# A change to a kernel

A Trainium2 kernel in raw Bass. Each change is traced through the code before it is run; then its result is given, and at the end why.

## The inputs

From the reference program:

~~~python
kernel_name = 'mk_xattn_seq_d1_seqx_r2_fdf5a8'
~~~

The reference program's inputs, by name, type and shape:

~~~text
x: float32 [2, 2048, 512]
ctx_1024: float32 [2, 77, 512]
mask_BxSxS2_bk0: bool [2, 2048, 77]
L0_xattn_qn_w: float32 [512]
L0_xattn_qn_b: float32 [512]
L0_xattn_cn_w: float32 [512]
L0_xattn_cn_b: float32 [512]
L0_xattn_n2_w: float32 [512]
L0_xattn_n2_b: float32 [512]
L0_xattn_q_w: float32 [512, 512]
L0_xattn_kv_w: float32 [512, 1024]
L0_xattn_proj_w: float32 [512, 512]
L0_xattn_proj_b: float32 [512]
L0_xattn_fc1_w: float32 [512, 2048]
L0_xattn_fc1_b: float32 [2048]
L0_xattn_fc2_w: float32 [2048, 512]
L0_xattn_fc2_b: float32 [512]
~~~

## The kernel

This version passes the check below. Parts that the changes do not touch are left out, as marked.

~~~python
import concourse.bass as bass
from concourse import mybir
F32 = mybir.dt.float32
F32R = mybir.dt.float32r
U8 = mybir.dt.uint8
ALU = mybir.AluOpType
ACT = mybir.ActivationFunctionType
AX = mybir.AxisListType
P = 128
EPS = 1e-5
FLT_MAX = 3.4028234663852886e38
HI, LO = 0, 1
PRODUCTS = ((HI, HI), (LO, HI), (HI, LO))
class Unit:
    def __init__(self, q, u):
        self.q, self.u = q, u
    def plus(self, d):
        return Unit(self.q + (self.u + d) // 2, (self.u + d) % 2)
# ... lines 19 to 22 left out
        self.sem, self.per, self.start = nc.alloc_semaphore(name), per, start
    def after(self, unit, i):
        return unit.q * (2 * self.per) + (unit.u * self.per + self.start + i + 1)
    def wait(self, eng, unit, i):
        value = self.after(unit, i)
        if isinstance(value, int) and value <= self.start:
            return
        eng.wait_ge(self.sem, value)
def build_block(nc, x, ctx, mask, qn_w, qn_b, cn_w, cn_b, n2_w, n2_b, q_w, kv_w, proj_w, proj_b,
                fc1_w, fc1_b, fc2_w, fc2_b, out):
    B, N, C = x.shape
    M = ctx.shape[1]
    HID = fc1_w.shape[1]
    H = 16
    D = C // H
    SCALE = D ** -0.5
    KT = C // P
    HG = P // D
    GM = HG * M
    UT = 2
# ... lines 43 to 47 left out
    NC = len(CHUNKS[0])
# ... lines 49 to 73 left out
    ident = at("ident", [P, P], F32)
    cols = at("cols", [P, 40], F32)
    qbias = at("qbias", [P, KT], F32)
    mhalf = at("mhalf", [P, 4], F32)
    wscale = at("wscale", [P, KT], F32)
    region1 = top[0]
    wq = [at(f"wq{s}", [P, KT, C], F32R) for s in "hl"]
# ... lines 81 to 84 left out
    wp = [at(f"wp{s}", [P, KT, C], F32R) for s in "hl"]
    vbd = at("vbd", [P, B, 2, KT * NC, P], F32R)
    S = at("S", [P, 2, UT, H * M], F32)
# ... lines 88 to 90 left out
    projb = at("projb", [P, C], F32)
# ... lines 92 to 99 left out
    qraw = at("qraw", [P, KT, C], F32)
    praw = at("praw", [P, KT, C], F32)
    cx = at("cx", [P, B, C], F32)
    cxT = at("cxT", [P, KT, B, M], F32)
    vtok = at("vtok", [P, B, 2, C], F32R)
    rows = at("rows", [40, P], F32)
    cbn = at("cbn", [P, B, 6], F32)
    cmv = at("cmv", [P, B, 2], F32)
    cve = at("cve", [P, B], F32)
    crs = at("crs", [P, B], F32)
# ... lines 110 to 126 left out
    nmax = at("nmax", [P, 2, UT, H], F32)
    esum = at("esum", [P, 2, UT, H], F32)
    rsum = at("rsum", [P, 2, UT, H], F32)
# ... lines 130 to 139 left out
    hT = [hT_0, hT_1]
    QNW, QNB, CNW, CNB, N2W, N2B, F1B = (4 * i for i in range(7))
    bank = [nc.alloc_psum_tensor(f"bank{i}", [P, 512], F32) for i in range(8)]
    bA, bS, bT, bV = bank[0:2], bank[2:4], bank[4:6], bank[6:8]
    bC, bF, bX = [bank[i] for i in (2, 3, 6, 7)], bank[0:2], bank[4]
    def sem(name):
        return nc.alloc_semaphore(name)
    d_rows, d_ctx, d_kw, d_vw, d_qw, d_pw, d_projb = (sem(f"d_{n}") for n in
                                                      ("rows", "ctx", "kw", "vw", "qw", "pw", "projb"))
    d_vbd = [sem("d_vbd0"), sem("d_vbd1")]
    d_x = [sem("d_x0"), sem("d_x1")]
    d_mask = [sem("d_mask0"), sem("d_mask1")]
    d_x2st = sem("d_x2st")
    p_ident, p_half, p_zero, p_crs = (sem(f"p_{n}") for n in ("ident", "half", "zero", "crs"))
    t_cols, v_cols, v_cve, v_ctx, t_ctxT, v_ctxT = (sem(n) for n in
                                                    ("t_cols", "v_cols", "v_cve", "v_ctx", "t_ctxT", "v_ctxT"))
    t_keys, a_keys, v_keys, t_vals, a_vals, v_vals = (sem(n) for n in
                                                      ("t_keys", "a_keys", "v_keys", "t_vals", "a_vals", "v_vals"))
# ... lines 158 to 163 stand in the diff
        return Count(nc, name, per, start)
    t_scores = count("t_scores", UT * KT)
    v_scores = count("v_scores", UT * KT, 2)
    v_max = count("v_max", UT)
    p_less = count("p_less", 1)
    a_exp = count("a_exp", UT)
    v_esum = count("v_esum", 1)
    v_rsum = count("v_rsum", UT)
    p_prob = count("p_prob", UT)
# ... lines 173 to 186 left out
    v_bn, v_mv, v_veps = count("v_bn", UT), count("v_mv", UT), count("v_veps", 1)
# ... lines 188 to 207 left out
    def f32(ap):
        return ap.bitcast(F32)
# ... lines 210 to 213 left out
    def static(n):
        return Unit(n // 2, n % 2)
    LOOP = (0, NU - 6)
    NORM2 = {NU - 6 + t: t for t in range(ST)}
    SPLIT = {NU - 2: (0, 1), NU - 1: (2, 3)}
# ... lines 219 to 225 stand in the diff
        for n in range(LOOP[1], NU):
            step(static(n), back=True, scores=n + 1 < NU, front=n + 2 < NU, norm=n + 3 < NU,
                 norm2=NORM2.get(n), split=SPLIT.get(n, ()))
    NORMS = [5 + 2 * t for t in range(ST)]
    assert NORMS[-1] + 2 < JT
    def blocks(eng, step):
        step(static(0), first=True)
# ... lines 233 to 260 left out
    def load_row(eng, i):
        v = (qn_w, qn_b, cn_w, cn_b, n2_w, n2_b, fc1_b)[i]
        eng.dma_start(rows[4 * i:4 * i + v.shape[0] // P, :], v.rearrange("(k p) -> k p", p=P)).then_inc(d_rows, 16)
    def sync_program(sp):
        def load_x(n):
            sp.dma_start(xr[:, bass.ds(n.slot(), 1), :, :],
                         x_v[n.u][:, bass.ds(n.q, 1), :, :]).then_inc(d_x[n.u], 16)
# ... lines 268 to 284 stand in the diff
            load_mask(static(n))
        sp.wait_ge(p_zero, 2)
        for b in range(B):
            sp.wait_ge(v_vals, b + 1)
            for odd, n, h, r0, r1 in PLACES:
                chunk0, head0 = START[CHUNKS[odd][n]], odd * GM + h * M
                sp.dma_start(
# ... lines 292 to 295 left out
        def step(k, more=True):
            v_res.wait(sp, k, UT - 1)
            sp.dma_start(x2_units[k.u][:, bass.ds(k.q, 1), :, :],
                         xr[:, bass.ds(k.slot(), 1), :, :]).then_inc(d_x2st, 16)
            if more:
                sp.wait_ge(d_x2st, k.q * 32 + (k.u * 16 + 16))
                load_x(k.plus(4))
                load_mask(k.plus(4))
        units(0, NU - 8, sp, step)
        def load_w1(j):
            if j >= 2:
                sp.wait_ge(v_w1, j - 1)
            sp.dma_start(w1raw[:, j % 2, :, :], fc1_v[j]).then_inc(d_w1[j % 2], 16)
        def load_w2(j):
            if j >= 2:
                sp.wait_ge(v_w2, j - 1)
            sp.dma_start(w2raw[:, j % 2, :], fc2_v[j]).then_inc(d_w2[j % 2], 16)
# ... lines 313 to 330 left out
        t_proj.wait(sp, last_unit, UT - 1)
        sp.wait_ge(d_x2st, 16 * NU)
# ... lines 333 to 346 left out
        for t in range(ST):
            v_out.wait(sp, static(NS - 1), t)
            sp.dma_start(out_blocks[:, NS - 1, t, :], x2[(NS - 1) % 2][:, t, :]).then_inc(d_out, 16)
        sp.wait_ge(d_out, 16 * (NS - 1 + ST))
    def gpsimd_program(pool):
        pool.memset(mhalf[:, :], -0.5).then_inc(p_half, 1)
        pool.memset(ident[:, :], 0.0).then_inc(p_ident, 1)
        pool.wait_ge(p_ident, 1)
        pool.affine_select(out=ident[:, :], in_=ident[:, :], compare_op=ALU.not_equal, fill=1.0, base=0,
                           pattern=[[-1, P]], channel_multiplier=1).then_inc(p_ident, 1)
# ... lines 357 to 366 stand in the diff
        def negative(n):
            pool.tensor_scalar(negm[:, n.u, :, :], mask_in[:, n.u, :, :], -FLT_MAX, 1.0, ALU.mult,
                               ALU.mult).then_inc(p_neg.sem, 1)
        def step(k, back=False, scores=False, front=False, norm=False, prep=None,
                 norm2=None, split=()):
# ... lines 372 to 413 stand in the diff
        def h_bias(n, t):
            if isinstance(n.q, int) and n.q == 0 and n.u == 0 and t == 0:
                pool.wait_ge(d_fc2b, 16)
            v_hhat.wait(pool, n, t)
            v = x2[n.u][:, t, :]
            pool.tensor_tensor(v, v, fc2b[:, :], ALU.add).then_inc(p_fc2b.sem, 1)
        pipeline(pool, step)
        def step2(s, first=False, last=False):
            for j in range(JT):
                if not last and j in NORMS:
                    h_rstd(s.plus(1), NORMS.index(j))
                    h_bias(s.plus(1), NORMS.index(j))
        blocks(pool, step2)
# ... lines 427 to 434 stand in the diff
            act.wait_ge(t_keys, 1)
            act.wait_ge(v_zero, 2)
# ... lines 437 to 457 stand in the diff
            b, s, f = k, k.plus(1), k.plus(2)
            def x_hi(t):
                t_xT.wait(act, f, t)
                t_q.wait(act, f.plus(-1), UT - 1)
                act.activation(xT[HI][:, :, t * P:(t + 1) * P], bA[t][:, :].rearrange("p (k n) -> p k n", k=KT),
                               ACT.Copy).then_inc(a_xT.sem, 1)
            def q_hi(h):
                t_q.wait(act, f, h)
                for m in (2 * h, 2 * h + 1):
                    i = act.activation(qT[HI][:, m, :], bA[h][:, (m % 2) * UN:(m % 2 + 1) * UN], ACT.Identity,
                                       bias=qbias[:, m:m + 1])
                i.then_inc(a_q.sem, 1)
            def prob_hi(g_):
                for t in range(UT):
                    i = g_ * UT + t
                    if i == 0:
                        t_av.wait(act, b.plus(-1), KT - 1)
# ... lines 475 to 478 left out
                    act.activation(PT[HI][:, slots, t * P:(t + 1) * P],
                                   bT[i % 2][:, 0:n * P].rearrange("p (c n) -> p c n", c=n),
                                   ACT.Copy).then_inc(a_probT.sem, 1)
            def av_hi(g_):
                if g_ == 0:
                    t_proj.wait(act, b.plus(-1), UT - 1)
                t_av.wait(act, b, g_)
                act.activation(aT[HI][:, g_, :], bV[g_ % 2][:, 0:UN], ACT.Copy).then_inc(a_av.sem, 1)
            def exps(t, lo, hi):
                if lo == 0:
                    v_max.wait(act, s, t)
                for h in range(lo, hi):
                    v = S[:, s.u, t, h * M:(h + 1) * M]
                    i = act.activation(v, v, ACT.Exp, bias=nmax[:, s.u, t, h:h + 1],
                                       accum_out=esum[:, s.u, t, h:h + 1])
                if hi == H:
                    i.then_inc(a_exp.sem, 1)
            def exp_all(t):
# ... lines 497 to 509 stand in the diff
                prob_hi(0)
            if scores:
                exps(0, 0, 4)
            if back:
# ... lines 514 to 526 stand in the diff
                av_hi(0)
                prob_hi(2)
            if scores and prep is None:
                exps(0, 6, 10)
            if back:
# ... lines 532 to 539 left out
            if scores and prep is None:
                exps(0, 12, 14)
            if front:
                q_hi(1)
            if back:
                av_hi(3)
# ... lines 546 to 553 stand in the diff
            act.wait_ge(d_w1[j % 2], 16 * (j // 2) + 16)
            if j == 0:
                t_q.wait(act, last_unit, UT - 1)
            if j == W1_AHEAD:
                t_proj.wait(act, last_unit, UT - 1)
            act.activation(w1[:, j, HI, :, :], w1raw[:, j % 2, :, :], ACT.Copy).then_inc(a_w1, 1)
        def w2_hi(j):
# ... lines 561 to 563 left out
            act.activation(w2[:, j, HI, :], w2raw[:, j % 2, :], ACT.Copy).then_inc(a_w2, 1)
        def h_hi(n, t):
            t_hT.wait(act, n, t)
            for k in range(KT):
                v = h_bank(n, t)[:, k * P:(k + 1) * P]
                i = act.activation(v, v, ACT.Identity,
                                   bias=cols[:, N2B + k:N2B + k + 1], scale=cols[:, N2W + k:N2W + k + 1])
            i.then_inc(a_hy.sem, 1)
            a_hy.wait(act, n, t)
            act.activation(hT[n.u][HI][:, :, t * P:(t + 1) * P],
                           h_bank(n, t)[:, :].rearrange("p (k n) -> p k n", k=KT), ACT.Copy).then_inc(a_hT.sem, 1)
        pipeline(act, step)
        def step2(s, first=False, last=False):
# ... lines 577 to 579 left out
            for j in range(JT):
                t_fc1.wait(act, s, j)
                v_glo.wait(act, s, j - 1)
                act.activation(g[:, :], bF[j % 2][:, :], ACT.Gelu,
                               bias=cols[:, F1B + j:F1B + j + 1]).then_inc(a_gelu.sem, 1)
# ... lines 585 to 588 left out
                if not last and j - 1 in NORMS:
                    h_hi(s.plus(1), NORMS.index(j - 1))
        blocks(act, step2)
    def vector_program(dve):
        for c in counts1:
            dve.sem_inc(c.sem, c.start)
# ... lines 595 to 638 stand in the diff
        def values_lo(b):
            dve.wait_ge(a_vals, b + 1)
            dve.tensor_tensor(vtok[0:M, b, LO, :], bank[6 + b][0:M, :], f32(vtok[0:M, b, HI, :]),
                              ALU.subtract).then_inc(v_vals, 1)
        def proj_weights(tiles):
            dve.wait_ge(a_wp, 1)
            for k in tiles:
                dve.tensor_tensor(wp[LO][:, k, :], praw[:, k, :], f32(wp[HI][:, k, :]), ALU.subtract).then_inc(v_wp, 1)
        def step(k, back=False, scores=False, front=False, norm=False, prep=None,
                 norm2=None, split=()):
            b, s, f, n = k, k.plus(1), k.plus(2), k.plus(3)
            def masked(t, g_):
                i = t * KT + g_
                if i == 0:
                    p_neg.wait(dve, s, 0)
                    t_probT.wait(dve, s.plus(-2), KT * UT - 1)
                t_scores.wait(dve, s, i)
                dve.tensor_tensor(S[:, s.u, t, g_ * GM:(g_ + 1) * GM].rearrange("p (h m) -> p h m", h=HG),
                                  s_bank(i, prep)[:, 0:GM].rearrange("p (h m) -> p h m", h=HG),
                                  negm[:, s.u, t, :].unsqueeze(1).to_broadcast([P, HG, M]),
                                  ALU.add).then_inc(v_scores.sem, 1)
            def maximum(t):
                v_scores.wait(dve, s, (t + 1) * KT - 1)
                dve.tensor_reduce(nmax[:, s.u, t, :], S[:, s.u, t, :].rearrange("p (h m) -> p h m", h=H), AX.X,
                                  ALU.max, negate=True).then_inc(v_max.sem, 1)
            def x_lo(t):
                a_xT.wait(dve, f, t)
                v = slice(t * P, (t + 1) * P)
                dve.tensor_tensor(xT[LO][:, :, v], bA[t][:, :].rearrange("p (k n) -> p k n", k=KT),
                                  f32(xT[HI][:, :, v]), ALU.subtract).then_inc(v_xT.sem, 1)
            def q_lo(h):
                a_q.wait(dve, f, h)
                for m in (2 * h, 2 * h + 1):
                    i = dve.scalar_tensor_tensor(out=qT[LO][:, m, :], in0=bA[h][:, (m % 2) * UN:(m % 2 + 1) * UN],
                                                 scalar=qbias[:, m:m + 1], in1=f32(qT[HI][:, m, :]),
                                                 op0=ALU.add, op1=ALU.subtract)
                i.then_inc(v_q.sem, 1)
            def prob_lo(g_, tiles=range(UT)):
                for t in tiles:
# ... lines 678 to 680 left out
                    slots, n = new_slots(g_)
                    dve.tensor_tensor(PT[LO][:, slots, v], bT[i % 2][:, 0:n * P].rearrange("p (c n) -> p c n", c=n),
                                      f32(PT[HI][:, slots, v]), ALU.subtract).then_inc(v_probT.sem, 1)
            def av_lo(g_):
# ... lines 685 to 697 stand in the diff
            def stats():
                dve.wait_ge(d_x[n.u], n.q * 16 + 16)
                for t in range(UT):
                    dve.bn_stats(bnst[:, t, :], xr[:, bass.ds(n.slot(), 1), t, :]).then_inc(v_bn.sem, 1)
            def variance():
                for t in range(UT):
                    dve.bn_aggr(mv[:, t, :], bnst[:, t, :]).then_inc(v_mv.sem, 1)
                v_mv.wait(dve, n, UT - 1)
                dve.tensor_scalar(veps[:, :], mv[:, :, 1], EPS, None, ALU.add).then_inc(v_veps.sem, 1)
            def normed():
                p_rstd.wait(dve, n, 0)
                for t in range(UT):
                    t_xT.wait(dve, n.plus(-1), t)
                    dve.tensor_scalar(xhat[:, t:t + 1, :], xr[:, bass.ds(n.slot(), 1), t, :], mv[:, t, 0:1],
                                      rstd[:, t:t + 1], ALU.subtract, ALU.mult).then_inc(v_xhat.sem, 1)
            def residual(t):
                t_proj.wait(dve, b, t)
# ... lines 715 to 740 stand in the diff
            if back:
                prob_lo(0, (0,))
            if scores and prep is None:
                maximum(0)
            if norm2 is not None:
                v_hbn.wait(dve, static(0), norm2)
                h_variance(static(0), norm2)
# ... lines 748 to 754 left out
            if scores:
                masked(1, 2)
            if norm and prep is None:
                stats()
                v_bn.wait(dve, n, UT - 1)
            if scores:
# ... lines 761 to 787 stand in the diff
            if norm and prep is None:
                normed()
            if scores and prep is None:
                maximum(1)
            if norm2 is not None:
                h_normed(static(0), norm2)
            if back:
                av_lo(2)
            if split:
                w1_lo(split[1])
            if front:
                q_lo(1)
            if back:
# ... lines 801 to 809 stand in the diff
            if back:
                residual(0)
            if norm2 is not None:
                h_lo(static(0), norm2)
            if back:
                residual(1)
        def w1_lo(j):
            dve.wait_ge(a_w1, j + 1)
            dve.tensor_tensor(w1[:, j, LO, :, :], w1raw[:, j % 2, :, :], f32(w1[:, j, HI, :, :]),
                              ALU.subtract).then_inc(v_w1, 1)
        def w2_lo(j):
            dve.wait_ge(a_w2, j + 1)
            dve.tensor_tensor(w2[:, j, LO, :], w2raw[:, j % 2, :], f32(w2[:, j, HI, :]),
                              ALU.subtract).then_inc(v_w2, 1)
        def h_stats(n, t):
            if t == 0:
                dve.wait_ge(d_x2[n.u], n.q * 16 + 16)
            dve.bn_stats(hbn[:, :], x2[n.u][:, t, :]).then_inc(v_hbn.sem, 1)
        def h_variance(n, t):
            dve.bn_aggr(hmv[:, :], hbn[:, :]).then_inc(v_hmv.sem, 1)
            v_hmv.wait(dve, n, t)
            dve.tensor_scalar(hve[:, :], hmv[:, 1:2], EPS, None, ALU.add).then_inc(v_hve.sem, 1)
        def h_normed(n, t):
            p_hrs.wait(dve, n, t)
            t_hT.wait(dve, n, t - 1)
            dve.tensor_scalar(hhat[:, :], x2[n.u][:, t, :], hmv[:, 0:1], hrs[:, 0:1], ALU.subtract,
                              ALU.mult).then_inc(v_hhat.sem, 1)
        def h_lo(n, t):
            a_hT.wait(dve, n, t)
            v = slice(t * P, (t + 1) * P)
            dve.tensor_tensor(hT[n.u][LO][:, :, v], h_bank(n, t)[:, :].rearrange("p (k n) -> p k n", k=KT),
                              f32(hT[n.u][HI][:, :, v]), ALU.subtract).then_inc(v_hT.sem, 1)
        pipeline(dve, step)
        def step2(s, first=False, last=False):
            def output(n, t):
                t_fc2.wait(dve, n, (JT - 1) * ST + t)
                p_fc2b.wait(dve, n, t)
                dve.tensor_tensor(x2[n.u][:, t, :], bC[t][:, :], x2[n.u][:, t, :], ALU.add).then_inc(v_out.sem, 1)
            for j in range(JT):
                a_gelu.wait(dve, s, j)
                t_fc2.wait(dve, s, (j - 3) * ST - 1)
                dve.tensor_copy(gT[HI][j % 4][:, :], g[:, :]).then_inc(v_ghi.sem, 1)
                norming = not last and j in NORMS
                if norming:
                    h_stats(s.plus(1), NORMS.index(j))
                    v_hbn.wait(dve, s.plus(1), NORMS.index(j))
# ... lines 856 to 858 left out
                dve.tensor_tensor(gT[LO][j % 4][:, :], g[:, :], f32(gT[HI][j % 4][:, :]),
                                  ALU.subtract).then_inc(v_glo.sem, 1)
# ... lines 861 to 867 left out
                if not last and j - 2 in NORMS:
                    h_lo(s.plus(1), NORMS.index(j - 2))
                if norming:
                    h_variance(s.plus(1), NORMS.index(j))
                    h_normed(s.plus(1), NORMS.index(j))
            if last:
                for t in range(ST):
                    output(s, t)
# ... lines 876 to 894 stand in the diff
            pe.wait_ge(v_ctxT, 1)
            pe.wait_ge(a_ctxT, 1)
            pe.wait_ge(d_kw, 16)
            for g_ in range(KT):
                for k in range(KT):
                    i = pe.matmul(bank[4 + g_ // 2][:, (g_ % 2) * B * M:(g_ % 2 + 1) * B * M],
                                  kvw[:, k, g_ * P:(g_ + 1) * P], cxT[:, k, :, :].rearrange("p b m -> p (b m)"),
                                  start=(k == 0), stop=(k == KT - 1))
            i.then_inc(t_keys, 1)
        def values(b):
            pe.wait_ge(d_vw, 16)
            for k in range(KT):
                i = pe.matmul(bank[6 + b][0:M, :], cxT[:, k, b, :], kvw[:, k, C:2 * C],
                              start=(k == 0), stop=(k == KT - 1))
            i.then_inc(t_vals, 1)
        def step(k, back=False, scores=False, front=False, norm=False, prep=None,
                 norm2=None, split=()):
            b, s, f = k, k.plus(1), k.plus(2)
            def score(t, g_):
# ... lines 914 to 916 left out
                v_scores.wait(pe, s, i - (2 if prep is None else 4))
# ... lines 918 to 920 left out
                mm.then_inc(t_scores.sem, 1)
            def x_T(t):
                v_xhat.wait(pe, f, t)
                v_q.wait(pe, f.plus(-1), t)
                if t == 0 and norm2:
                    v_hT.wait(pe, static(0), norm2 - 1)
                for c in range(KT):
                    mm = pe.transpose(bA[t][:, c * P:(c + 1) * P], xhat[:, t, c * P:(c + 1) * P], ident[:, :])
                mm.then_inc(t_xT.sem, 1)
            def q(m):
                if m == 0:
                    v_xT.wait(pe, f, UT - 1)
                n = 0
                for c in range(KT):
                    for w, d in PRODUCTS:
                        mm = pe.matmul(bA[m // 2][:, (m % 2) * UN:(m % 2 + 1) * UN], wq[w][:, c, m * P:(m + 1) * P],
                                       xT[d][:, c, :], start=(n == 0), stop=(n == 3 * KT - 1))
                        n += 1
                if m % 2:
                    mm.then_inc(t_q.sem, 1)
            def prob_T1(g_, t):
                i = g_ * UT + t
                if g_ == 0:
                    p_prob.wait(pe, b, t)
# ... lines 945 to 952 left out
            def av(g_):
# ... lines 954 to 956 left out
                if g_ < 2:
                    v_res.wait(pe, b.plus(-1), g_)
# ... lines 959 to 967 left out
            def proj(t):
                n = 0
                for c in range(KT):
                    if t == 0 and c in (0, KT - 1):
                        v_av.wait(pe, b, KT - 2 + (c > 0))
                    for w, d in PRODUCTS:
                        mm = pe.matmul(bV[t][:, :], aT[d][:, c, t * P:(t + 1) * P], wp[w][:, c, :],
# ... lines 975 to 995 stand in the diff
                score(0, 0)
                score(0, 1)
            if front and prep is None:
                x_T(0)
                x_T(1)
            if back:
# ... lines 1002 to 1026 left out
            if front:
                q(2)
            if back:
                av(1)
                prob_T(3)
# ... lines 1032 to 1039 stand in the diff
                h_T(static(0), norm2)
            if back:
                proj(0)
                proj(1)
# ... lines 1044 to 1058 left out
        def h_T(n, t):
# ... lines 1060 to 1062 left out
            else:
                v_q.wait(pe, static(NU - 4 + t), 0)
# ... lines 1065 to 1119 left out
~~~

## The check

Each version is built for the chip and then run in the instruction-level simulator with its race detector on. The run must end, and the outputs must be finite and agree with the reference within bounds. A version can fail by a data race, a semaphore race, a deadlock, NaN or inf, wrong values, a read of memory that it has not written, or a refusal by the build. The simulator fills memory that was never written with NaN and refuses most reads of bytes that still belong to an earlier tile. The race detector takes semaphore waits and drains, with what follows from them, as order. Queue order serves between TensorE's matmuls and transposes, except in the row-tile case below; on another engine it does not order a compute instruction's write after an earlier compute instruction's read, whatever the distance. It also counts as data races, when nothing orders them, two engines on one PSUM bank and 32-partition quadrant, reads included; two matmuls from different row tiles of one tiling mode into one bank and quadrant; and two Pool instructions in which different Q7 cores both read or both write the same 16 partitions, the cores being counted from each operand's start partition. A wait on an engine's compute instruction covers its earlier compute instructions. Most reads of SBUF or PSUM bytes last written under another tensor's name are refused, padding included.

## Change 1, to the kernel above

~~~diff
--- before.py
+++ after.py
@@ -158,6 +158,8 @@
     t_qbias, v_qbias, v_wscale, a_wq, v_wq, a_wp, v_wp = (sem(n) for n in ("t_qbias", "v_qbias", "v_wscale", "a_wq",
                                                                            "v_wq", "a_wp", "v_wp"))
     a_ctxT = sem("a_ctxT")
+    d_qk = [sem(f"d_qw{k}") for k in range(KT)]
+    p_less0, v_esum0 = sem("p_less0"), sem("v_esum0")
     s_chain = sem("v_chain")
     v_zero = sem("v_zero")
     def count(name, per, start=0):
@@ -219,7 +221,7 @@
     W1_AHEAD = 4
     assert W1_AHEAD == sum(len(j) for j in SPLIT.values())
     def pipeline(eng, step):
-        step(static(-3), norm=True)
+        step(static(-3), norm=True, prep="rows")
         step(static(-2), front=True, norm=True, prep="q")
         step(static(-1), scores=True, front=True, norm=True, prep="scores")
         units(*LOOP, eng, lambda k: step(k, back=True, scores=True, front=True, norm=True))
@@ -268,17 +270,18 @@
         def load_mask(n):
             sp.dma_start(mask_in[:, n.u:n.u + 1, :, :],
                          mask_v[n.u][:, bass.ds(n.q, 1), :, :]).then_inc(d_mask[n.u], 16)
-        sp.dma_start(cx[0:M, :, :], ctx.rearrange("b m c -> m b c")).then_inc(d_ctx, 16)
+        load_x(static(0))
         for i in range(3):
             load_row(sp, i)
+        sp.dma_start(cx[0:M, :, :], ctx.rearrange("b m c -> m b c")).then_inc(d_ctx, 16)
         load_mask(static(0))
         load_mask(static(1))
-        load_x(static(0))
+        sp.wait_ge(d_kw, 16)
+        load_x(static(1))
+        sp.wait_ge(d_vw, 16)
+        load_x(static(2))
         sp.dma_start(projb[:, :], proj_b.rearrange("(a c) -> a c", a=1).to_broadcast([P, C])).then_inc(d_projb, 16)
-        sp.wait_ge(d_x[0], 16)
-        load_x(static(1))
-        load_x(static(2))
-        sp.wait_ge(d_x[1], 16)
+        sp.wait_ge(d_pw, 16)
         load_x(static(3))
         for n in (2, 3):
             p_neg.wait(sp, static(n - 2), 0)
@@ -357,10 +360,6 @@
         pool.wait_ge(p_half, 1)
         def power(dst, src, n):
             return pool.tensor_tensor(dst, src, mhalf[0:n, 0:src.shape[1]], ALU.pow)
-        pool.wait_ge(v_cve, 1)
-        power(crs[0:M, :], cve[0:M, :], M).then_inc(p_crs, 1)
-        for b in range(B):
-            pool.memset(f32(vbd[:, b, :, :, :]).rearrange("p a b c -> p (a b c)"), 0.0).then_inc(p_zero, 1)
         def may_negate(n):
             pool.wait_ge(d_mask[n.u], n.q * 16 + 16)
             v_scores.wait(pool, n.plus(-2), UT * KT - 1)
@@ -372,42 +371,65 @@
             def add_projb(t):
                 v = xr[:, bass.ds(k.slot(), 1), t, :]
                 pool.tensor_tensor(v, v, projb[:, :].unsqueeze(1), ALU.add).then_inc(p_projb.sem, 1)
-            if front:
-                may_negate(k.plus(2))
-            if back:
-                add_projb(0)
-            if front:
-                negative(k.plus(2))
-            if back:
-                add_projb(1)
             def x_rstd():
                 n = k.plus(3)
                 v_veps.wait(pool, n, 0)
                 v_xhat.wait(pool, n.plus(-1), UT - 1)
                 power(rstd[:, :], veps[:, :], P).then_inc(p_rstd.sem, 1)
+            def less_max(t):
+                n = k.plus(1)
+                v = S[:, n.u, t, :].rearrange("p (h m) -> p h m", h=H)
+                return pool.tensor_tensor(v, v, nmax[:, n.u, t, :].unsqueeze(2).to_broadcast([P, H, M]), ALU.add)
+            def probs(t):
+                n = k.plus(1)
+                v_rsum.wait(pool, n, t)
+                v = S[:, n.u, t, :].rearrange("p (h m) -> p h m", h=H)
+                pool.tensor_tensor(v, v, rsum[:, n.u, t, :].unsqueeze(2).to_broadcast([P, H, M]),
+                                   ALU.mult).then_inc(p_prob.sem, 1)
+            if prep == "rows":
+                x_rstd()
+                pool.wait_ge(v_cve, 1)
+                power(crs[0:M, :], cve[0:M, :], M).then_inc(p_crs, 1)
+                return
+            if prep == "q":
+                may_negate(k.plus(2))
+                negative(k.plus(2))
+                x_rstd()
+                for b in range(B):
+                    pool.memset(f32(vbd[:, b, :, :, :]).rearrange("p a b c -> p (a b c)"), 0.0).then_inc(p_zero, 1)
+                return
+            if prep == "scores":
+                v_max.wait(pool, k.plus(1), 0)
+                less_max(0).then_inc(p_less0, 1)
+                v_max.wait(pool, k.plus(1), 1)
+                less_max(1).then_inc(p_less.sem, 1)
+                may_negate(k.plus(2))
+                negative(k.plus(2))
+                probs(0)
+                x_rstd()
+                probs(1)
+                pool.wait_ge(d_projb, 16)
+                return
+            if front:
+                may_negate(k.plus(2))
+            if back:
+                add_projb(0)
+            if front:
+                negative(k.plus(2))
+            if back:
+                add_projb(1)
             if norm2 is not None:
                 h_rstd(static(0), norm2)
-            if norm and prep is None:
+            if norm:
                 x_rstd()
             if scores:
-                n = k.plus(1)
-                v_max.wait(pool, n, 1)
-                v = S[:, n.u, 1, :].rearrange("p (h m) -> p h m", h=H)
-                pool.tensor_tensor(v, v, nmax[:, n.u, 1, :].unsqueeze(2).to_broadcast([P, H, M]),
-                                   ALU.add).then_inc(p_less.sem, 1)
+                v_max.wait(pool, k.plus(1), 1)
+                less_max(1).then_inc(p_less.sem, 1)
             if norm2 is not None:
                 h_bias(static(0), norm2)
-            if norm and prep is not None:
-                x_rstd()
             if scores:
-                n = k.plus(1)
                 for t in range(UT):
-                    v_rsum.wait(pool, n, t)
-                    v = S[:, n.u, t, :].rearrange("p (h m) -> p h m", h=H)
-                    pool.tensor_tensor(v, v, rsum[:, n.u, t, :].unsqueeze(2).to_broadcast([P, H, M]),
-                                       ALU.mult).then_inc(p_prob.sem, 1)
-            if prep == "scores":
-                pool.wait_ge(d_projb, 16)
+                    probs(t)
         def h_rstd(n, t):
             v_hve.wait(pool, n, t)
             power(hrs[:, :], hve[:, :], P).then_inc(p_hrs.sem, 1)
@@ -427,8 +449,9 @@
     def scalar_program(act):
         for i in range(3, 7):
             load_row(act, i)
+        for kk in range(KT):
+            act.dma_start(qraw[:, kk, :], q_w.rearrange("(k p) n -> k p n", p=P)[kk]).then_inc(d_qk[kk], 16)
         act.dma_start(kvw[:, :, 0:C], kv_w[:, 0:C].rearrange("(k p) n -> p k n", p=P)).then_inc(d_kw, 16)
-        act.dma_start(qraw[:, :, :], q_w.rearrange("(k p) n -> p k n", p=P)).then_inc(d_qw, 16)
         act.dma_start(kvw[:, :, C:2 * C], kv_w[:, C:2 * C].rearrange("(k p) n -> p k n", p=P)).then_inc(d_vw, 16)
         act.dma_start(praw[:, :, :], proj_w.rearrange("(k p) n -> p k n", p=P)).then_inc(d_pw, 16)
         def keys_hi():
@@ -437,21 +460,21 @@
             for h2 in range(2):
                 for h in range(HG):
                     i = act.activation(key_block(HI, h2, h), key_psum(h2, h), ACT.Copy)
-            i.then_inc(a_keys, 1)
+                i.then_inc(a_keys, 1)
         def values_hi(b):
             act.wait_ge(t_vals, b + 1)
             act.activation(vtok[0:M, b, HI, :], bank[6 + b][0:M, :], ACT.Copy).then_inc(a_vals, 1)
         act.wait_ge(p_half, 1)
         act.activation(qbias[:, :], mhalf[:, :], ACT.Copy)
-        act.wait_ge(v_cols, 1)
-        act.wait_ge(t_ctxT, 1)
-        for k in range(KT):
-            i = act.activation(cxT[:, k, 1, :], bank[3][:, k * M:(k + 1) * M], ACT.Identity,
-                               bias=cols[:, CNB + k:CNB + k + 1], scale=cols[:, CNW + k:CNW + k + 1])
-        i.then_inc(a_ctxT, 1)
-        act.wait_ge(v_wscale, 1)
-        act.wait_ge(d_qw, 16)
-        for k in range(KT):
+        def ctxT_half():
+            act.wait_ge(v_cols, 1)
+            act.wait_ge(t_ctxT, 1)
+            for k in range(KT):
+                i = act.activation(cxT[:, k, 1, :], bank[3][:, k * M:(k + 1) * M], ACT.Identity,
+                                   bias=cols[:, CNB + k:CNB + k + 1], scale=cols[:, CNW + k:CNW + k + 1])
+            i.then_inc(a_ctxT, 1)
+        def wq_hi(k):
+            act.wait_ge(d_qk[k], 16)
             act.activation(wq[HI][:, k, :], qraw[:, k, :], ACT.Copy, scale=wscale[:, k:k + 1]).then_inc(a_wq, 1)
         def step(k, back=False, scores=False, front=False, norm=False, prep=None,
                  norm2=None, split=()):
@@ -497,13 +520,42 @@
                 p_less.wait(act, s, 0)
                 v = S[:, s.u, t, :]
                 act.activation(v, v, ACT.Exp).then_inc(a_exp.sem, 1)
+            def exp_all0():
+                act.wait_ge(p_less0, 1)
+                v = S[:, s.u, 0, :]
+                act.activation(v, v, ACT.Exp).then_inc(a_exp.sem, 1)
+            if prep == "rows":
+                return
+            if prep == "q":
+                act.wait_ge(v_wscale, 1)
+                wq_hi(0)
+                wq_hi(1)
+                x_hi(0)
+                x_hi(1)
+                wq_hi(2)
+                wq_hi(3)
+                ctxT_half()
+                act.wait_ge(v_qbias, 1)
+                q_hi(0)
+                keys_hi()
+                q_hi(1)
+                values_hi(0)
+                act.wait_ge(d_pw, 16)
+                act.activation(wp[HI][:, :, :], praw[:, :, :], ACT.Copy).then_inc(a_wp, 1)
+                return
+            if prep == "scores":
+                x_hi(0)
+                x_hi(1)
+                exp_all0()
+                exp_all(1)
+                t_scores.wait(act, s, UT * KT - 1)
+                q_hi(0)
+                q_hi(1)
+                values_hi(1)
+                return
             if front:
                 x_hi(0)
                 x_hi(1)
-            if prep == "q":
-                keys_hi()
-                act.wait_ge(d_pw, 16)
-                act.activation(wp[HI][:, :, :], praw[:, :, :], ACT.Copy).then_inc(a_wp, 1)
             if split:
                 w1_hi(split[0])
             if back:
@@ -514,13 +566,6 @@
                 prob_hi(1)
             if scores:
                 exps(0, 4, 6)
-            if prep == "q":
-                act.wait_ge(v_qbias, 1)
-            if prep == "scores":
-                exps(0, 6, 8)
-                values_hi(0)
-                exps(0, 8, 16)
-                exp_all(1)
             if front:
                 q_hi(0)
             if back:
@@ -546,8 +591,6 @@
             if scores and prep is None:
                 exps(0, 14, 16)
                 exp_all(1)
-            if prep == "scores":
-                values_hi(1)
             if norm2 is not None:
                 h_hi(static(0), norm2)
         def w1_hi(j):
@@ -595,44 +638,45 @@
         def zero_keys(part):
             dve.memset(f32(kbd[part][:, :, :, :]).rearrange("p a b c -> p (a b c)"), 0.0).then_inc(v_zero, 1)
         zero_keys(HI)
-        dve.wait_ge(d_ctx, 16)
-        for b in range(B):
-            i = dve.bn_stats(cbn[0:M, b, :], cx[0:M, b, :])
-        i.then_inc(s_chain, 1)
-        dve.wait_ge(s_chain, 1)
-        for b in range(B):
-            i = dve.bn_aggr(cmv[0:M, b, :], cbn[0:M, b, :])
-        i.then_inc(s_chain, 1)
-        dve.wait_ge(s_chain, 2)
-        dve.tensor_scalar(cve[0:M, :], cmv[0:M, :, 1], EPS, None, ALU.add).then_inc(v_cve, 1)
-        dve.wait_ge(p_crs, 1)
-        for b in range(B):
-            i = dve.tensor_scalar(cx[0:M, b, :], cx[0:M, b, :], cmv[0:M, b, 0:1], crs[0:M, b:b + 1],
-                                  ALU.subtract, ALU.mult)
-        i.then_inc(v_ctx, 1)
-        dve.wait_ge(t_cols, 1)
-        dve.tensor_copy(cols[:, :], bank[7][:, 0:40]).then_inc(v_cols, 1)
-        dve.wait_ge(v_cols, 1)
-        dve.tensor_scalar(wscale[:, :], cols[:, QNW:QNW + KT], SCALE, None, ALU.mult).then_inc(v_wscale, 1)
-        dve.wait_ge(t_ctxT, 1)
-        for k in range(KT):
-            i = dve.tensor_scalar(cxT[:, k, 0, :], bank[2][:, k * M:(k + 1) * M],
-                                  cols[:, CNW + k:CNW + k + 1], cols[:, CNB + k:CNB + k + 1], ALU.mult, ALU.add)
-        i.then_inc(v_ctxT, 1)
-        zero_keys(LO)
-        def q_weights():
-            dve.wait_ge(v_wscale, 1)
+        def ctx_stats():
+            dve.wait_ge(d_ctx, 16)
+            for b in range(B):
+                i = dve.bn_stats(cbn[0:M, b, :], cx[0:M, b, :])
+            i.then_inc(s_chain, 1)
+        def ctx_variance():
+            dve.wait_ge(s_chain, 1)
+            for b in range(B):
+                i = dve.bn_aggr(cmv[0:M, b, :], cbn[0:M, b, :])
+            i.then_inc(s_chain, 1)
+            dve.wait_ge(s_chain, 2)
+            dve.tensor_scalar(cve[0:M, :], cmv[0:M, :, 1], EPS, None, ALU.add).then_inc(v_cve, 1)
+        def ctx_normed():
+            dve.wait_ge(p_crs, 1)
+            for b in range(B):
+                i = dve.tensor_scalar(cx[0:M, b, :], cx[0:M, b, :], cmv[0:M, b, 0:1], crs[0:M, b:b + 1],
+                                      ALU.subtract, ALU.mult)
+            i.then_inc(v_ctx, 1)
+        def columns():
+            dve.wait_ge(t_cols, 1)
+            dve.tensor_copy(cols[:, :], bank[7][:, 0:40]).then_inc(v_cols, 1)
+            dve.wait_ge(v_cols, 1)
+            dve.tensor_scalar(wscale[:, :], cols[:, QNW:QNW + KT], SCALE, None, ALU.mult).then_inc(v_wscale, 1)
+        def ctxT_half():
+            dve.wait_ge(t_ctxT, 1)
             for k in range(KT):
-                dve.wait_ge(a_wq, k + 1)
-                i = dve.scalar_tensor_tensor(out=wq[LO][:, k, :], in0=qraw[:, k, :], scalar=wscale[:, k:k + 1],
-                                             in1=f32(wq[HI][:, k, :]), op0=ALU.mult, op1=ALU.subtract)
-            i.then_inc(v_wq, 1)
+                i = dve.tensor_scalar(cxT[:, k, 0, :], bank[2][:, k * M:(k + 1) * M],
+                                      cols[:, CNW + k:CNW + k + 1], cols[:, CNB + k:CNB + k + 1], ALU.mult, ALU.add)
+            i.then_inc(v_ctxT, 1)
+        def wq_lo(k):
+            dve.wait_ge(a_wq, k + 1)
+            dve.scalar_tensor_tensor(out=wq[LO][:, k, :], in0=qraw[:, k, :], scalar=wscale[:, k:k + 1],
+                                     in1=f32(wq[HI][:, k, :]), op0=ALU.mult, op1=ALU.subtract).then_inc(v_wq, 1)
         def q_bias():
             dve.wait_ge(t_qbias, 1)
-            dve.tensor_scalar(qbias[:, :], bank[2][:, 0:KT], SCALE, None, ALU.mult).then_inc(v_qbias, 1)
+            dve.tensor_scalar(qbias[:, :], bank[7][:, 64:64 + KT], SCALE, None, ALU.mult).then_inc(v_qbias, 1)
         def keys_lo():
-            dve.wait_ge(a_keys, 1)
             for h2 in range(2):
+                dve.wait_ge(a_keys, h2 + 1)
                 for h in range(HG):
                     i = dve.tensor_tensor(key_block(LO, h2, h), key_psum(h2, h), f32(key_block(HI, h2, h)), ALU.subtract)
             i.then_inc(v_keys, 1)
@@ -685,13 +729,17 @@
                 a_av.wait(dve, b, g_)
                 dve.tensor_tensor(aT[LO][:, g_, :], bV[g_ % 2][:, 0:UN], f32(aT[HI][:, g_, :]),
                                   ALU.subtract).then_inc(v_av.sem, 1)
+            def sum_of(t):
+                a_exp.wait(dve, s, t)
+                return dve.tensor_reduce(esum[:, s.u, t, :], S[:, s.u, t, :].rearrange("p (h m) -> p h m", h=H), AX.X,
+                                         ALU.add)
             def exp_sum():
-                a_exp.wait(dve, s, 1)
-                dve.tensor_reduce(esum[:, s.u, 1, :], S[:, s.u, 1, :].rearrange("p (h m) -> p h m", h=H), AX.X,
-                                  ALU.add).then_inc(v_esum.sem, 1)
+                sum_of(1).then_inc(v_esum.sem, 1)
             def recip(t):
                 if t == 1:
                     v_esum.wait(dve, s, 0)
+                elif prep == "scores":
+                    dve.wait_ge(v_esum0, 1)
                 else:
                     a_exp.wait(dve, s, 0)
                 dve.reciprocal(rsum[:, s.u, t, :], esum[:, s.u, t, :]).then_inc(v_rsum.sem, 1)
@@ -715,26 +763,67 @@
                 p_projb.wait(dve, b, t)
                 v = xr[:, bass.ds(b.slot(), 1), t, :]
                 dve.tensor_tensor(v, bV[t][:, :].unsqueeze(1), v, ALU.add).then_inc(v_res.sem, 1)
+            if prep == "rows":
+                stats()
+                columns()
+                v_bn.wait(dve, n, UT - 1)
+                variance()
+                ctx_stats()
+                normed()
+                ctx_variance()
+                return
             if prep == "q":
-                q_weights()
+                wq_lo(0)
+                wq_lo(1)
+                x_lo(0)
+                x_lo(1)
+                ctx_normed()
+                wq_lo(2)
+                wq_lo(3)
+                q_bias()
+                ctxT_half()
+                zero_keys(LO)
+                stats()
+                v_bn.wait(dve, n, UT - 1)
+                variance()
+                q_lo(0)
+                keys_lo()
+                q_lo(1)
+                normed()
+                values_lo(0)
+                return
+            if prep == "scores":
+                for g_ in range(KT):
+                    masked(0, g_)
+                maximum(0)
+                for g_ in range(KT):
+                    masked(1, g_)
+                maximum(1)
+                x_lo(0)
+                x_lo(1)
+                sum_of(0).then_inc(v_esum0, 1)
+                recip(0)
+                exp_sum()
+                recip(1)
+                stats()
+                v_bn.wait(dve, n, UT - 1)
+                variance()
+                q_lo(0)
+                q_lo(1)
+                normed()
+                values_lo(1)
+                proj_weights(range(KT))
+                return
             if scores:
                 masked(0, 0)
                 masked(0, 1)
-            if front and prep != "scores":
+            if front:
                 x_lo(0)
                 x_lo(1)
             if norm2 is not None:
                 h_stats(static(0), norm2)
             if split:
                 w1_lo(split[0])
-            if prep == "q":
-                stats()
-                v_bn.wait(dve, n, UT - 1)
-                variance()
-                keys_lo()
-                q_bias()
-                normed()
-                proj_weights((0,))
             if scores:
                 masked(0, 2)
                 masked(0, 3)
@@ -761,27 +850,11 @@
                 masked(1, 3)
             if norm and prep is None:
                 variance()
-            if prep == "scores":
-                maximum(0)
-                x_lo(0)
-                x_lo(1)
-            if scores and prep is not None:
-                maximum(1)
-            if prep == "scores":
-                stats()
-                v_bn.wait(dve, n, UT - 1)
-                variance()
-                values_lo(0)
-                recip(0)
-                exp_sum()
-                recip(1)
             if back:
                 av_lo(0)
                 prob_lo(2)
             if front:
                 q_lo(0)
-            if prep == "q":
-                proj_weights(range(1, KT))
             if back:
                 av_lo(1)
                 prob_lo(3)
@@ -801,9 +874,6 @@
                 av_lo(3)
             if scores and prep is None:
                 recip(0)
-            if prep == "scores":
-                normed()
-                values_lo(1)
             if scores and prep is None:
                 exp_sum()
                 recip(1)
@@ -876,19 +946,21 @@
         blocks(dve, step2)
     def tensor_program(pe):
         pe.wait_ge(p_ident, 2)
-        pe.wait_ge(v_ctx, 1)
-        for b in range(B):
-            for k in range(KT):
-                i = pe.transpose(bank[2 + b][:, k * M:(k + 1) * M], cx[0:M, b, k * P:(k + 1) * P], ident[0:M, 0:M])
-        i.then_inc(t_ctxT, 1)
         pe.wait_ge(d_rows, 16 * 7)
         pe.transpose(bank[7][:, 0:40], rows[:, :], ident[0:40, 0:40]).then_inc(t_cols, 1)
+        def ctx_T():
+            pe.wait_ge(v_ctx, 1)
+            for b in range(B):
+                for k in range(KT):
+                    i = pe.transpose(bank[2 + b][:, k * M:(k + 1) * M], cx[0:M, b, k * P:(k + 1) * P], ident[0:M, 0:M])
+            i.then_inc(t_ctxT, 1)
         def q_bias():
             pe.wait_ge(v_cols, 1)
-            pe.wait_ge(d_qw, 16)
+            for k in range(KT):
+                pe.wait_ge(d_qk[k], 16)
             for m in range(KT):
                 for k in range(KT):
-                    i = pe.matmul(bank[2][:, m:m + 1], qraw[:, k, m * P:(m + 1) * P], cols[:, QNB + k:QNB + k + 1],
+                    i = pe.matmul(bank[7][:, 64 + m:65 + m], qraw[:, k, m * P:(m + 1) * P], cols[:, QNB + k:QNB + k + 1],
                                   start=(k == 0), stop=(k == KT - 1))
             i.then_inc(t_qbias, 1)
         def keys():
@@ -975,21 +1047,33 @@
                                        start=(n == 0), stop=(n == 3 * KT - 1))
                         n += 1
                 mm.then_inc(t_proj.sem, 1)
+            if prep == "rows":
+                return
             if prep == "q":
-                keys()
                 x_T(0)
                 x_T(1)
+                ctx_T()
                 q_bias()
-                pe.wait_ge(v_wq, 1)
-            elif prep == "scores":
-                x_T(0)
-                x_T(1)
+                pe.wait_ge(v_wq, KT)
+                q(0)
+                q(1)
+                keys()
+                q(2)
+                q(3)
+                values(0)
+                return
+            if prep == "scores":
                 pe.wait_ge(v_keys, 1)
-                pe.wait_ge(v_wp, KT)
                 for t in range(UT):
                     for g_ in range(KT):
                         score(t, g_)
-                values(0)
+                x_T(0)
+                x_T(1)
+                for m in range(KT):
+                    q(m)
+                values(1)
+                pe.wait_ge(v_wp, KT)
+                return
             if split and not scores:
                 fc1(static(0), 1, first=True, parts=(0, 1))
             if scores and prep is None:
@@ -1032,8 +1116,6 @@
                 av(2)
             if front:
                 q(3)
-            if prep == "scores":
-                values(1)
             if back:
                 av(3)
             if norm2 is not None:
~~~

### Trace

1. Hunks in diff order.
- Semaphores: adds `d_qk[0..3]`, `p_less0`, `v_esum0`.
- `pipeline`: step(-3) gets `prep="rows"`.
- SP: `load_x(0)` comes first. The waits on `d_x[0]` and `d_x[1]` go, and waits on `d_kw`, `d_vw`, `d_pw` come in.
- Pool: `crs` and the `vbd` zeroing move into the prep steps. Adds `less_max` and `probs`.
- ACT: four `qraw` DMAs, `a_keys` incremented twice, `wq_hi`, `ctxT_half`, `exp_all0`, explicit prep orders.
- DVE: prologue split into functions, `wq_lo(k)` increments `v_wq` four times, q bias read from bank 7 columns 64..67, `sum_of(0)`, three prep orders.
- PE: columns first, `ctx_T` moved into "q", q bias into bank 7, `values(0)` in "q", `values(1)` in "scores".

2. Take "rows" first (k=-3, n=0). DVE: `stats` waits `d_x[0] >= 16`, `columns` waits `t_cols`, then `variance`, `ctx_stats`, `normed` (needs `p_rstd`), `ctx_variance`. Pool: `x_rstd` waits `v_veps` of unit 0, then `v_cve`. PE gives `t_cols` after `p_ident` 2 and `d_rows` 112. DVE signals veps before it waits for rstd, and cve comes after `normed`, matching Pool's order. No cycle.

3. "q" (k=-2, f=0, n=1). ACT: `v_wscale`, wq 0 and 1, `x_hi` 0 and 1, wq 2 and 3, `ctxT_half`, then `v_qbias`. DVE: wq_lo 0 and 1, `x_lo`, `ctx_normed` on `p_crs`, wq_lo 2 and 3, `q_bias`, `ctxT_half`. PE: `x_T` on `v_xhat`, `ctx_T` on `v_ctx`, `q_bias`, `v_wq >= 4`, q(0), q(1), `keys`, q(2), q(3), `values(0)`. DVE's `q_bias` needs only PE's `t_qbias`, which follows `v_ctx`. `keys` needs `v_ctxT` and `a_ctxT`, both issued before `q_lo(0)` or `q_hi(0)`. `keys_hi` waits `v_zero` 2, and `zero_keys(LO)` precedes `q_lo(0)`. Pool's `x_rstd` for unit 1 waits veps 1, produced before DVE's `normed`. All of it can proceed.

4. Does `variance` for unit 1 overwrite `mv` while `normed` of unit 0 still reads it? DVE's `x_lo(1)` waits `a_xT`, ACT waits `t_xT`, and PE waits `v_xhat`. That chain carries completion of `normed(0)` back to DVE. For unit 2 the same chain passes through `x_lo` in "scores". `veps` is guarded by `p_rstd`, and `rstd` by Pool's `v_xhat.wait`.

5. PSUM. Bank 7 columns 0:40 are written by the transpose and read by `columns`; PE waits `v_cols` before its q bias matmuls to columns 64..67. DVE reads them after `t_qbias`. Next on bank 7 is `values(1)`, after PE's `v_keys >= 1`; `keys_lo` follows DVE's `q_bias`, so that read is covered. Each bias column is a complete group before the next start, so bits cleared over the bank spoil no open sum. Banks 2 and 3 are read by the two `ctxT_half` parts, and PE waits `v_ctxT` and `a_ctxT` in `keys`, before any score.

6. Keys: `a_keys` now rises after each h2, and DVE starts on h2=0 while ACT may be on h2=1. Do they touch one bank? `key_psum` is left out, so its mapping is not settled here. Matmul output g_ goes to `bank[4 + g_ // 2]`, which would suit h2 as the bank index.

7. "scores" (k=-1, s=0, f=1, n=2). `s_bank` is left out. PE emits eight scores, with waits on score i-4; DVE masks 0..3 and takes `maximum(0)`, then masks 4..7 and takes `maximum(1)`. Pool: `less_max(0)` on `v_max` 0, `less_max(1)`, mask 1 negated, `probs(0)`. ACT first does `x_hi`, which needs PE's `x_T` after the scores; `x_T` waits `v_q` of unit 0, already given. DVE's `x_lo`, then `sum_of(0)` waits `a_exp` 0, fed by `p_less0`. `recip(0)` waits `v_esum0`, `recip(1)` waits `v_esum`. Pool's veps for unit 2 follows `recip(1)` on DVE, and `probs(0)` needs only `recip(0)`. No cycle here. SP's `p_neg` waits for units 0 and 1 are met by "q" and "scores", and `v_vals` by the two `values_lo` calls.

8. Initialised operands: `qbias` gets ACT's early copy, then DVE's write after `a_wq` waits that cover it. `q_lo` waits `a_q`, which follows `v_qbias`. `wscale` reads follow `v_wscale` through `a_wq`. `cx` is rewritten only after `p_crs`, behind its own statistics.

9. Now the SP loads. `load_x(n)` increments `d_x[n.u]`, so units 0 and 2 share `d_x[0]`, and units 1 and 3 share `d_x[1]`. The removed `sp.wait_ge(d_x[0], 16)` stood before `load_x(static(2))`, and `sp.wait_ge(d_x[1], 16)` before `load_x(static(3))`. What orders x0's completion before x2's issue now? SP waits `d_kw >= 16` and `d_vw >= 16`. Those are raised by ACT-queue DMAs of `kvw`, which wait on neither x0 nor anything derived from it. The same holds for `d_pw` and x1.

10. Consumer: DVE's `stats` for unit 0 has `dve.wait_ge(d_x[n.u], n.q * 16 + 16)`, that is `d_x[0] >= 16`. With x0 and x2 both possibly in flight, each adds up to 16 by ones from its engines. The value 16 can be reached by, say, 10 from x0 and 6 from x2. The Trainium skill's DMA page describes this case: two in-flight DMAs sharing a semaphore let the earlier threshold pass before the first has landed. It also says completion is not FIFO per issuing engine, so the common SP queue does not help.

11. Could another wait restore the order before x2? SP's preceding instructions are loads of x0, rows, ctx and masks, then the `d_kw` wait, `load_x(1)` and the `d_vw` wait. None waits on a DVE semaphore. The first later SP wait tied to compute is `p_neg.wait(sp, static(0), 0)`, after x3 is issued. Unit 1 has the same fault: its `stats` waits `d_x[1] >= 16`, while x3 needs only `d_pw`.

12. Is it like this in the steady loop? There `load_x(k.plus(4))` comes after `v_res` of k. DVE reached that after `stats` for k+3 and, a step earlier, for k+2, so the k+2 wait had been met. Masks 2 and 3 wait for `p_neg`. Only the prologue x loads lost their order.

13. Weighing: no cycle was found, and the printed PSUM and scratch accesses close; `key_psum` and `s_bank` stay unseen. The missing order on `d_x[0]`, repeated on `d_x[1]`, lies in the code whatever the timing, and is met first, at DVE's first `stats`. In simulated time x0 probably lands well before x2, so values would probably be right, but the detector judges order and not luck. The possible early read of `xr` follows from the same fault. The forecast is a semaphore race on `d_x`.

Verdict before the run: it fails with a semaphore race (chance of passing: 10 in 100).

### Result

The version failed with a semaphore race.

~~~text
SemaphoreRace: SP (I-131) increments semaphore 109:d_x0 from 16 to 32 and is not ordered after DVE (I-1790)'s wait for it >= 16, which can be met by SP (I-121) (incremented it to 16) and also by this update: on hardware the wait may pass after either.
~~~

## Trying a fix

Step 9 found this fault. I-121 is `load_x(static(0))`, I-131 `load_x(static(2))`, I-1790 the wait in `stats`. SP must wait for `d_x[0]` at 16 before x2, and for `d_x[1]` before x3, the same slip; the weight waits can stay.

~~~diff
--- before.py
+++ after.py
@@ -280,7 +280,9 @@
         load_x(static(1))
         sp.wait_ge(d_vw, 16)
+        sp.wait_ge(d_x[0], 16)
         load_x(static(2))
         sp.dma_start(projb[:, :], proj_b.rearrange("(a c) -> a c", a=1).to_broadcast([P, C])).then_inc(d_projb, 16)
         sp.wait_ge(d_pw, 16)
+        sp.wait_ge(d_x[1], 16)
         load_x(static(3))
         for n in (2, 3):
~~~

Each second increment of `d_x[0]` and `d_x[1]` now follows the full first count, so a DVE wait for 16 can be met only by its own unit. Both loads waited for are issued earlier on SP and depend on no compute, so no cycle arises. The remaining risk is a hidden second fault in the reordered prologue, most likely around the left-out `key_psum` and `s_bank`; the printed accesses close, so a pass is expected. Chance of passing: 83 in 100.

The patched version passed the check.

The pass confirms that both pairs of x loads are ordered again; as both waits went in together, it does not show that each of them was needed, and the patched version was not run on a chip. The patch cures the fault and keeps the pacing on `kvw` and `praw`. It gives up having x0 and x2, or x1 and x3, in flight together. One semaphore per slot of `xr` would be another place to mend.

## Why change 1 failed

A threshold proves that a load has landed only if every load on that semaphore that it does not count is ordered after the wait, or after the increments that it counted. Before the change, SP's own waits on `d_x[0]` and `d_x[1]` supplied the second of these orders.

A chip would be exposed too (not run): DVE could read part of `xr` early.

The trace in hindsight. Steps 9 to 11 decided it, and they hold. Step 12's order for the steady loop holds too.

Step 5's "Next on bank 7 is `values(1)`" rests on the left-out `s_bank`, and step 6 leaves `key_psum` open, as it says. The patched version touches neither and passes, so the check finds no fault there. The second fault named, on `d_x[1]`, never had a message of its own; the code shows it, and the patched version waits for that semaphore before `load_x(static(3))`.

To carry over. When prologue DMA loads are re-paced with waits on other transfers, check, for each wait on a reused DMA semaphore, that every load it does not count is still ordered after that wait, or after the increments that it counts, directly or through other waits. Loads that are only waited for together, as the seven on `d_rows` are, need no order among themselves.
